# A change to a kernel

A Trainium2 kernel in raw Bass. Each change is traced through the code before it is run; then its result is given, and at the end why.

## The inputs

From the reference program:

~~~python
kernel_name = 'mk_seq_preln_d4_jaxref_r8_6b16f7'
~~~

The reference program's inputs, by name, type and shape:

~~~text
L0_attn_x: float32 [8, 512, 128]
L0_attn_Wq: float32 [128, 128]
L0_attn_Wk: float32 [128, 64]
L0_attn_Wv: float32 [128, 64]
L0_attn_memory: float32 [64, 64]
L0_attn_memory_norm: float32 [64]
L0_attn_memory_weight: float32 [1]
L0_ffn_gate_v: float32 [8, 128]
L0_ffn_gate_g: float32 [8]
L0_ffn_gate_b: float32 [8]
L0_ffn_w1_v: float32 [8, 512, 128]
L0_ffn_w1_g: float32 [8, 512]
L0_ffn_b1: float32 [8, 512]
L0_ffn_w2_v: float32 [8, 128, 512]
L0_ffn_w2_g: float32 [8, 128]
L0_ffn_b2: float32 [8, 128]
L1_attn_qK: float32 [128, 128]
L1_attn_qV: float32 [128, 128]
L1_attn_kK: float32 [128, 128]
L1_attn_kV: float32 [128, 128]
L1_attn_vK: float32 [128, 128]
L1_attn_vV: float32 [128, 128]
L1_attn_pK: float32 [128, 128]
L1_attn_pV: float32 [128, 128]
L1_attn_fK: float32 [512, 128]
L1_attn_fV: float32 [512, 128]
L1_ffn_Wg: float32 [128, 6]
L1_ffn_bg: float32 [6]
L1_ffn_W1: float32 [6, 128, 256]
L1_ffn_b1: float32 [6, 256]
L1_ffn_W2: float32 [6, 256, 128]
L1_ffn_b2: float32 [6, 128]
L2_attn_fw_in_w: float32 [512, 128]
L2_attn_fw_conv_w: float32 [256, 1, 4]
L2_attn_fw_conv_b: float32 [256]
L2_attn_fw_xproj_w: float32 [40, 256]
L2_attn_fw_dt_w: float32 [256, 8]
L2_attn_fw_dt_b: float32 [256]
L2_attn_fw_Alog: float32 [256, 16]
L2_attn_fw_Dp: float32 [256]
L2_attn_fw_out_w: float32 [128, 256]
L2_attn_bw_in_w: float32 [512, 128]
L2_attn_bw_conv_w: float32 [256, 1, 4]
L2_attn_bw_conv_b: float32 [256]
L2_attn_bw_xproj_w: float32 [40, 256]
L2_attn_bw_dt_w: float32 [256, 8]
L2_attn_bw_dt_b: float32 [256]
L2_attn_bw_Alog: float32 [256, 16]
L2_attn_bw_Dp: float32 [256]
L2_attn_bw_out_w: float32 [128, 256]
L2_attn_proj_w: float32 [128, 256]
L2_attn_proj_b: float32 [128]
L2_attn_ln_w: float32 [128]
L2_attn_ln_b: float32 [128]
L2_ffn_gate_W: float32 [128, 8]
L2_ffn_W1: float32 [8, 128, 64]
L2_ffn_b1: float32 [8, 64]
L2_ffn_W2: float32 [8, 64, 128]
L2_ffn_b2: float32 [8, 128]
L2_ffn_Ws1: float32 [128, 64]
L2_ffn_bs1: float32 [64]
L2_ffn_Ws2: float32 [64, 128]
L2_ffn_bs2: float32 [128]
L2_ffn_route_scale: float32 []
L3_attn_Wq: float32 [128, 128]
L3_attn_Wk: float32 [128, 128]
L3_attn_Wv: float32 [128, 128]
L3_ffn_gate_w: float32 [16, 128]
L3_ffn_expert_bias: float32 [16]
L3_ffn_w_gate: float32 [16, 128, 128]
L3_ffn_w_up: float32 [16, 128, 128]
L3_ffn_w_down: float32 [16, 128, 128]
L3_ffn_shared_gate_w: float32 [128, 128]
L3_ffn_shared_up_w: float32 [128, 128]
L3_ffn_shared_down_w: float32 [128, 128]
~~~

## The kernel

This version passes the check below. Parts that the changes do not touch are left out, as marked.

~~~python
from contextlib import ExitStack
import concourse.bass as bass
from concourse import mybir
F32 = mybir.dt.float32
BF16 = mybir.dt.bfloat16
ALU = mybir.AluOpType
ACT = mybir.ActivationFunctionType
AX = mybir.AxisListType
P = 128
NB = 8
L = 512
T = NB * L
NT = T // P
TC = L // P
D = 128
# ... lines 16 to 23 left out
    def __init__(self, eng, sem, base=0):
        self.eng, self.sem, self.value = eng, sem, base
# ... lines 26 to 33 left out
    S.pending, S.clears, S.n_cleared = [], [], len(clears)
# ... lines 35 to 73 left out
def layer_norm(nc, S, src, dst, finish=None):
# ... lines 75 to 77 left out
    S.pending, S.clears, S.primes = [], [], []
# ... lines 79 to 81 left out
    with ExitStack() as ctx:
# ... lines 83 to 90 left out
        mean = ctx.enter_context(nc.psum_tensor(f"ln_mean{call}", [P, 4, L], F32))
        spread = mean
# ... lines 93 to 105 left out
        def _(pe):
# ... lines 107 to 122 left out
            with pe.Fori(0, NB // 2 - 2) as i:
# ... lines 124 to 131 left out
            for c in range(NB):
                pe.wait_ge(S.ln_normed, base + c + 1)
                for t in range(TC):
                    last = nc.tensor.matmul(spread[:, c % 4, t * P:(t + 1) * P], S.sel[:, c * TC + t, :],
# ... lines 136 to 138 left out
        def _(dve):
            for sem, count in primes:
                dve.sem_inc(sem, count)
            with dve.Fori(0, NB) as c:
# ... lines 143 to 147 left out
            nc.vector.tensor_scalar(v[:, :], var[:, :], EPS, None, ALU.add)
# ... lines 149 to 151 left out
            chain(nc.vector.tensor_scalar(v[:, :], v[:, :], -0.5, 1.5, ALU.mult, ALU.add))
# ... lines 153 to 162 left out
            with dve.Fori(0, NB) as c:
                dve.wait_ge(S.ln_spread, base + c + 1)
                nc.vector.tensor_tensor(dst[:, chunk(c)], dst[:, chunk(c)], slot(spread, c, 4),
# ... lines 166 to 170 left out
        def _(act):
            with act.Fori(0, NB // 2) as i:
# ... lines 173 to 185 left out
def gates(nc, S, f, h):
    E, EG, K, kind = f.E, f.EG, f.K, f.kind
    with ExitStack() as ctx:
# ... lines 189 to 207 left out
        def wide(col):
            return col[:, :].rearrange("p (t o) -> p t o", o=1).to_broadcast([P, NT, E])
        def rows(vec):
            return vec.rearrange("p (o e) -> p o e", o=1).to_broadcast([P, NT, E])
# ... lines 212 to 229 left out
        def _(act):
# ... lines 231 to 236 left out
            for c in range(NB):
                act.wait_ge(f.turned_done, c + 1)
                nc.scalar.activation(f.gates_b[:, c * L:(c + 1) * L],
                                     turned[:, c % 2, :, :].rearrange("p t n -> p (t n)"),
                                     ACT.Copy).then_inc(f.turned_copied, 1)
# ... lines 242 to 245 left out
        def _(dve):
# ... lines 247 to 251 left out
            if kind in ("mask", "softmax"):
                step(nc.vector.tensor_tensor(key[:, :, :], logits[:, :, :], rows(f.router_bias), ALU.add))
# ... lines 254 to 256 left out
            else:
                dve.wait_ge(f.score_done, 1)
                step(nc.vector.tensor_tensor(key[:, :, :], score[:, :, :], rows(f.router_bias), ALU.add))
            for e in range(E):
                for lo, hi, op in ((0, e, ALU.is_ge), (e + 1, E, ALU.is_gt)):
                    if hi > lo:
                        last = nc.vector.tensor_tensor(beats[:, :, e, lo:hi], key[:, :, lo:hi],
                                                       key[:, :, e:e + 1].to_broadcast([P, NT, hi - lo]), op)
            step(last)
            step(nc.vector.tensor_reduce(rank[:, :, :], beats[:, :, :, :], AX.X, ALU.add))
            if kind == "mask":
                step(nc.vector.tensor_scalar(gate[:, :, 0:E], rank[:, :, :], float(K), None, ALU.is_lt))
            else:
# ... lines 270 to 278 left out
                step(nc.vector.tensor_reduce(total[:, :], picked[:, :, :], AX.X, ALU.add))
# ... lines 280 to 297 left out
def experts(nc, S, f, h):
    U, R, LAG = len(f.units), 4, 2
# ... lines 300 to 308 left out
    with ExitStack() as ctx:
        hid = ctx.enter_context(nc.psum_tensor(f"{f.name}_hid", [P, 4, L], F32))
        spread = ctx.enter_context(nc.psum_tensor(f"{f.name}_spread", [P, 2, L], F32))
# ... lines 312 to 321 left out
        free = f.multiplied if gated else f.activated
        @block.tensor
        def _(pe):
            with pe.Fori(0, NB) as c:
                for step in range(U + LAG):
# ... lines 327 to 343 left out
                    if step < U and groups[group_of[step]][0] == step:
                        g = group_of[step]
                        pe.wait_ge(f.scaled, U * c + prior_group(g))
                        nc.tensor.matmul(spread[:, g % 2, :], f.units[step].gate, f.gates_b[:, chunk(c)],
# ... lines 348 to 352 left out
        def _(act):
            with act.Fori(0, NB) as c:
# ... lines 355 to 362 left out
        def _(dve):
            def scale(c, u):
# ... lines 365 to 367 left out
                if gated:
                    dve.wait_ge(f.multiplied, U * c + U + u + 1)
# ... lines 370 to 372 left out
                nc.vector.tensor_tensor(s[:, u % R, :], (m if gated else a)[:, u % R, :], spread[:, g % 2, :],
                                        ALU.mult).then_inc(f.scaled, 1)
            with dve.Fori(0, NB) as c:
                for u in range(U):
                    if gated:
                        dve.wait_ge(f.activated, U * c + U + u + 1)
                        nc.vector.tensor_tensor(m[:, u % R, :], a[:, u % R, :], hid[:, 2 * (u % 2) + 1, :],
                                                ALU.mult).then_inc(f.multiplied, 1)
# ... lines 381 to 390 left out
                nc.vector.tensor_tensor(S.x[:, chunk(c)], S.x[:, chunk(c)], y[:, :], ALU.add).then_inc(f.added, 1)
def normalise_weights(nc, S, f):
    E, HT = f.E, 4
    with ExitStack() as ctx:
# ... lines 395 to 431 left out
        def _(dve):
# ... lines 433 to 442 left out
            nc.vector.tensor_tensor(w2, w2, norm2[:, :].rearrange("p (e o d) -> p e o d", e=E, o=1)
                                    .to_broadcast([P, E, HT, D]), ALU.mult).then_inc(f.prep_done, 1)
# ... lines 445 to 463 left out
    s, sem = State(), S.sem
# ... lines 465 to 487 left out
    S.at = s
    S.setup_primes += [(s.maxed, 3), (s.exp_done, 2), (s.pv_done, 2), (s.evacuated, 2)]
def attend(nc, S, a):
# ... lines 491 to 493 left out
    with ExitStack() as ctx:
# ... lines 495 to 526 left out
        def steps(eng, body):
            body(0, True, False, 0)
            body(1, True, True, 1)
            with eng.Fori(1, NB // 2) as i:
# ... lines 531 to 541 left out
        def _(sp):
# ... lines 543 to 589 left out
            with sp.Fori(1, NB // 2 - 1) as i:
# ... lines 591 to 742 left out
        def _(act):
# ... lines 744 to 750 left out
            def evacuate(bb, g):
# ... lines 752 to 754 left out
                nc.scalar.activation(pv_sb[g % 2][:, :], pv[:, :], ACT.Copy).then_inc(s.evacuated, 1)
# ... lines 756 to 805 left out
    s, sem = State(), S.sem
# ... lines 807 to 813 left out
    S.pj = s
    S.setup_primes += [(s.copied, 3), (s.q_parts, 2), (s.k_parts, 2), (s.stored[0], STORES), (s.stored[1], STORES)]
def layer0_project(nc, S, inp, a):
    s, sem = S.pj, S.sem
# ... lines 818 to 822 left out
    with ExitStack() as ctx:
# ... lines 824 to 840 left out
        def _(sp):
# ... lines 842 to 850 left out
            with sp.Fori(0, NB // 2) as i:
# ... lines 852 to 866 left out
        def _(pe):
# ... lines 868 to 890 left out
            with pe.Fori(0, NB // 2 - 1) as i:
# ... lines 892 to 896 left out
        def _(act):
            act.wait_ge(loaded, 16 * 8)
            nc.scalar.activation(S.w_mem[:, :], S.w_mem[:, :], ACT.Sigmoid).then_inc(prepared, 1)
            with act.Fori(0, NB // 2) as i:
                for k in range(2):
# ... lines 902 to 904 left out
                    nc.scalar.activation(qf[k][:, :], q_ps[:, :], ACT.Copy).then_inc(s.copied, 1)
                    act.wait_ge(s.projected, 3 * c + 2)
                    act.wait_ge(s.k_parts, c + 1)
                    nc.scalar.activation(kf[k][:, :], k_ps[0:KV, :], ACT.Copy).then_inc(s.copied, 1)
                    act.wait_ge(s.projected, 3 * c + 3)
                    act.wait_ge(s.stored[k], STORES // 2 * (c - k) + STORES)
                    nc.scalar.activation(vf[k][:, :, :], v_ps[:, :, 0:KV], ACT.Copy).then_inc(s.copied, 1)
# ... lines 912 to 914 left out
        def _(pool):
            with pool.Fori(0, NB // 2) as i:
# ... lines 917 to 928 left out
        def _(dve):
# ... lines 930 to 937 left out
            nc.vector.tensor_scalar(S.w_dot[:, :], S.w_mem[:, :], -1.0, 1.0, ALU.mult, ALU.add)
# ... lines 939 to 947 left out
            def elu(c, base):
                chain = Chain(dve, s.q_step, base)
                dve.wait_ge(expd, c + 1)
                chain(nc.vector.tensor_scalar(sg[:, :], e[:, :], -1.0, 1.0, ALU.mult, ALU.add))
                chain(nc.vector.reciprocal(sg[:, :], sg[:, :]))
                chain(nc.vector.tensor_tensor(sg[:, :], e[:, :], sg[:, :], ALU.mult))
                nc.vector.scalar_tensor_tensor(out=sg[:, :], in0=sg[:, :], scalar=2.0, in1=high[:, :],
                                               op0=ALU.mult, op1=ALU.add).then_inc(sigma, 1)
            def merge(c, base):
# ... lines 957 to 960 left out
                nc.vector.scalar_tensor_tensor(out=S.x[:, chunk(c)], in0=inv[:, :], scalar=S.w_mem[:, 0:1],
                                               in1=S.x[:, chunk(c)], op0=ALU.mult, op1=ALU.add).then_inc(merged, 1)
# ... lines 963 to 969 left out
            with dve.Fori(0, NB // 2 - 1) as i:
# ... lines 971 to 973 left out
def combine(nc, S, a, dst, weight=None):
    sem, nm = S.sem, a.name
    den_loaded, inverse, picked = sem(f"{nm}_den_loaded"), sem(f"{nm}_inverse"), sem(f"{nm}_picked")
    num_loaded = [sem(f"{nm}_num_loaded{k}") for k in range(4)]
    spread, multiplied = sem(f"{nm}_spread"), sem(f"{nm}_multiplied")
    with ExitStack() as ctx:
# ... lines 980 to 986 left out
        def _(sp):
            sp.dma_start(den[:, :], rows[:, DH, :]).then_inc(den_loaded, 16)
            for b in range(NB):
                if b >= 4:
                    sp.wait_ge(multiplied, b - 3)
# ... lines 992 to 1000 left out
        def _(pe):
            pe.wait_ge(picked, 2)
            pe.wait_ge(inverse, 1)
            for b in range(NB):
                if b >= 4:
                    pe.wait_ge(multiplied, b - 3)
                nc.tensor.matmul(inv[:, b % 4, :], pick[:, b, :], den[:, :], start=True, stop=True).then_inc(spread, 1)
        @block.vector
        def _(dve):
            dve.wait_ge(den_loaded, 16)
            nc.vector.reciprocal(den[:, :], den[:, :]).then_inc(inverse, 1)
            for b in range(NB):
                dve.wait_ge(num_loaded[b % 4], 16 * (b // 4 + 1))
                dve.wait_ge(spread, b + 1)
                to = dst[:, b * L:(b + 1) * L]
                if weight is None:
                    nc.vector.tensor_tensor(to, num[:, b % 4, :], inv[:, b % 4, :], ALU.mult).then_inc(multiplied, 1)
                else:
# ... lines 1019 to 1021 left out
                    nc.vector.scalar_tensor_tensor(out=to, in0=num[:, b % 4, :], scalar=weight, in1=to,
                                                   op0=ALU.mult, op1=ALU.add).then_inc(multiplied, 1)
# ... lines 1024 to 1029 left out
    s, sem = State(), S.sem
# ... lines 1031 to 1041 left out
    S.pt = s
    S.setup_primes += [(s.expd, 2), (s.turned, 4), (s.taken, 2), (s.summed, 2), (s.merged, 1)]
def pattention(nc, S, name, src, keys, values, groups, a=None, merge=None):
# ... lines 1045 to 1055 left out
    with ExitStack() as ctx:
# ... lines 1057 to 1075 left out
        if a is not None:
            @block.sync
            def _(sp):
                with sp.Fori(0, NB // 2) as i:
# ... lines 1080 to 1094 left out
        def _(pool):
# ... lines 1096 to 1108 left out
            with pool.Fori(0, NB // 2 - 1) as i:
# ... lines 1110 to 1117 left out
        def _(pe):
            if s.loaded_count:
                pe.wait_ge(s.loaded, s.loaded_count)
            with pe.Fori(0, NB // 2) as i:
# ... lines 1122 to 1160 left out
        def _(act):
            with act.Fori(0, NB // 2) as i:
                for u in range(10):
# ... lines 1164 to 1173 left out
                    if u >= 2:
# ... lines 1175 to 1179 left out
                        nc.scalar.activation(turned[k][:, :, (v % 4) * P:(v % 4 + 1) * P],
                                             tp[:, v % 2, 0:nt * P].rearrange("p (n m) -> p n m", m=P),
                                             ACT.Copy).then_inc(s.taken, 1)
                        if v % 4 == 3 and a is not None:
# ... lines 1184 to 1186 left out
                            nc.scalar.activation(qf[k][:, :], outs[0][:, :], ACT.Copy).then_inc(pj.copied, 1)
                            act.wait_ge(pj.projected, 3 * (pc + c) + 2)
                            act.wait_ge(pj.k_parts, pc + c + 1)
                            nc.scalar.activation(kf[k][:, :], outs[1][:, :], ACT.Copy).then_inc(pj.copied, 1)
                            act.wait_ge(pj.projected, 3 * (pc + c) + 3)
                            act.wait_ge(pj.stored[k], s0 + STORES * i + STORES)
                            nc.scalar.activation(vf[k][:, :], outs[2][:, :], ACT.Copy).then_inc(pj.copied, 1)
        @block.vector
        def _(dve):
# ... lines 1196 to 1210 left out
            with dve.Fori(0, NB // 2) as i:
# ... lines 1212 to 1219 left out
                            merge(dve, 2 * i + k, y)
                    if a is not None and u >= 6:
                        k = u - 6
                        c = 2 * i + k
                        dve.wait_ge(pj.copied, 3 * (pc + c) + 4)
                        dve.wait_ge(pj.stored[k], s0 + STORES * i + STORES)
                        chain = Chain(dve, pj.q_step, pj.q_steps + 3 * c)
                        split3(chain, nc.vector, qf[k][:, :], q_rest[:, :], qp[k]).then_inc(pj.q_parts, 1)
        s.step_base += 16 * NB // 2
def layer1_attention(nc, S, inp):
    a = new_attention(nc, S, "a1", 16, True)
    s = S.pt
    with ExitStack() as ctx:
        def sb(n, shape, dt=F32):
            return ctx.enter_context(nc.sbuf_tensor(f"a1_{n}", shape, dt))
        g = sb("g", [D, T])
        keys, fkeys, pkeys = sb("keys", [D, 3 * P]), sb("fkeys", [D, 4 * P]), sb("pkeys", [D, P])
        values, fvalues, pvalues = sb("values", [P, 3, D]), sb("fvalues", [P, 4, D]), sb("pvalues", [P, D])
        s.loaded = S.sem("a1_loaded")
        loads = [(keys[:, 0:P], inp["a1_qKT"]), (keys[:, P:2 * P], inp["a1_kKT"]), (keys[:, 2 * P:], inp["a1_vKT"]),
                 (values[:, 0, :], inp["L1_attn_qV"]), (values[:, 1, :], inp["L1_attn_kV"]),
                 (values[:, 2, :], inp["L1_attn_vV"]), (pkeys[:, :], inp["a1_pKT"]), (pvalues[:, :], inp["L1_attn_pV"]),
                 (fkeys[:, :], inp["a1_fKT"]), (fvalues[:, :, :], inp["L1_attn_fV"].rearrange("(n p) c -> p n c", p=P))]
        S.pending += [(dst, src, s.loaded) for dst, src in loads]
        s.loaded_count = 16 * len(loads)
        layer_norm(nc, S, S.h, g)
        pattention(nc, S, "a1q", g, keys[:, :], [values[:, n, :] for n in range(3)], [1, 1, 1], a=a)
        attend(nc, S, a)
        combine(nc, S, a, g)
        def merge_inner(dve, c, y):
            nc.vector.tensor_tensor(g[:, chunk(c)], S.h[:, chunk(c)], y[:, :], ALU.add).then_inc(s.merged, 1)
        s.merged_base = 0
        pattention(nc, S, "a1p", g, pkeys[:, :], [pvalues[:, :]], [1], merge=merge_inner)
        layer_norm(nc, S, g, S.h)
        def merge_outer(dve, c, y):
            nc.vector.tensor_tensor(g[:, chunk(c)], g[:, chunk(c)], y[:, :], ALU.add).then_inc(s.merged, 1)
            dve.wait_ge(s.merged, s.merged_base + c + 2)
            nc.vector.tensor_tensor(S.x[:, chunk(c)], S.x[:, chunk(c)], g[:, chunk(c)], ALU.add)
        s.merged_base = NB
        pattention(nc, S, "a1f", S.h, fkeys[:, :], [fvalues[:, n, :] for n in range(4)], [4], merge=merge_outer)
LOG1P = ((1.0091787943684127, 1.1116931889027009), (-0.08503787137606685, 3.273833261641785),
         (-1.43055840539456, 2.7158022586526567), (-2.329466773006516, 0.4346164918572432))
LOG1P_SCALE = 0.0051261021233726485
def layer2_mamba(nc, S, inp):
    sem = S.sem
    INNER, STATES, RANK, TAPS = 2 * D, 16, D // 16, 4
# ... lines 1266 to 1272 stand in the diff
        proj, small = sb("proj", [P, H2, D]), sb("small", [P, 3])
        loaded, prepared, stepped, limited = (sem(f"a2_{n}") for n in ("loaded", "prepared", "stepped", "limited"))
        with ExitStack() as inner:
            def si(n, shape, dt=F32):
                return inner.enter_context(nc.sbuf_tensor(f"a2_{n}", shape, dt))
            cols = {}
            width = 0
            for name, n in (("in", 2 * INNER), ("xproj", H2 * (96 + RANK)), ("out", H2 * D), ("dt_b", H2),
                            ("conv_b", H2), ("Dp", H2), ("Alog", H2 * STATES)):
                cols[name] = (width, width + n)
                width += n
            pack = [si(f"pack{d}", [P, width]) for d in range(2)]
            def w(d, name):
                lo, hi = cols[name]
                return pack[d][:, lo:hi]
            taps = [si(f"taps{d}", [P, TAPS, INNER]) for d in range(2)]
            dt_w = [si(f"dt_w{d}", [96 + RANK, INNER]) for d in range(2)]
            diag = [si(f"diag{d}", [P, H2, P]) for d in range(2)]
            neg_a = [si(f"neg_a{d}", [P, H2 * STATES]) for d in range(2)]
            capped_a = [si(f"capped_a{d}", [P, H2, STATES]) for d in range(2)]
            peak = si("peak", [P, H2, 1])
            u, sz, delta = (si(n, [P, 2, H2, L]) for n in ("u", "sz", "delta"))
            soft_t, soft_r = (si(n, [P, H2, L]) for n in ("soft_t", "soft_r"))
            square = si("square", [P, 2, H2, L])
            shifts = si("shifts", [P, len(LOG1P)])
            xp = si("xp", [96 + RANK, L])
# ... lines 1299 to 1304 stand in the diff
            du = inner.enter_context(nc.psum_tensor("a2_du", [P, H2, L], F32))
            drive = inner.enter_context(nc.psum_tensor("a2_drive", [P, H2, L], F32))
            bc_rows = nc.dram_tensor("a2_bc_rows", (2, 2 * STATES, L), F32).ap()
            with nc.Block() as block:
                @block.sync
                def _(sp):
                    for d, (pk, cv, dw) in enumerate(((inp["a2_fw_packT"], inp["a2_fw_convT"], inp["a2_fw_dtT"]),
                                                      (inp["a2_bw_packT"], inp["a2_bw_convT"], inp["a2_bw_dtT"]))):
                        sp.dma_start(pack[d][:, :], pk).then_inc(loaded, 16)
                        sp.dma_start(taps[d][:, :, :].rearrange("p j c -> p (j c)"), across(cv, TAPS * INNER)
                                     ).then_inc(loaded, 16)
                        sp.dma_start(dt_w[d][96:, :], dw).then_inc(loaded, 16)
                    sp.dma_start(proj[:, :, :].rearrange("p k c -> p (k c)"), inp["a2_projT"]).then_inc(loaded, 16)
                    sp.dma_start(small[:, :], inp["a2_smallT"]).then_inc(loaded, 16)
                @block.vector
                def _(dve):
                    for q, (shift, _) in enumerate(LOG1P):
                        nc.vector.memset(shifts[:, q:q + 1], shift)
                    dve.wait_ge(loaded, 8 * 16)
                    for d in range(2):
                        nc.vector.tensor_scalar(w(d, "Alog"), w(d, "Alog"), 88.0, None, ALU.min).then_inc(limited, 1)
                    for d in range(2):
                        nc.vector.tensor_tensor(
                            taps[d][:, :, :], taps[d][:, :, :],
                            w(d, "in")[:, 0:INNER].rearrange("p (o c) -> p o c", o=1).to_broadcast([P, TAPS, INNER]),
                            ALU.mult)
                        for k in range(H2):
                            nc.vector.tensor_scalar(diag[d][:, k, :], S.ident[:, :], w(d, "Dp")[:, k:k + 1], None,
                                                    ALU.mult)
                        dve.wait_ge(prepared, d + 1)
                        nc.vector.tensor_scalar(neg_a[d][:, :], neg_a[d][:, :], -1.0, None, ALU.mult)
                @block.scalar
                def _(act):
                    act.wait_ge(limited, 2)
                    for d in range(2):
                        nc.scalar.activation(neg_a[d][:, :], w(d, "Alog"), ACT.Exp).then_inc(prepared, 1)
            conv_done, u_done, z_done, sz_done = (sem(f"a2_{n}_done") for n in ("conv", "u", "z", "sz"))
# ... lines 1342 to 1350 stand in the diff
            STEPS_DVE = 5
            def wait(eng, s, value):
                if not isinstance(value, int) or value > 0:
                    eng.wait_ge(s, value)
            def h_of(b, off=0, n=L):
                return S.h[:, bass.ds(b * L + off, n)]
# ... lines 1357 to 1372 stand in the diff
                    last.then_inc(y_done, 1)
            def pe_out(U, d):
                nc.tensor.wait_ge(gated_done, U + 1)
                for k in range(H2):
                    lo = cols["out"][0] + k * D
                    last = nc.tensor.matmul(bank[:, 0, :], pack[d][:, lo:lo + D], gated[:, k, :],
                                            start=(k == 0), stop=(k == H2 - 1))
                last.then_inc(o_summed, 1)
            def pe_project(b, U):
                nc.tensor.wait_ge(o_done, U + 1)
                for d in range(2):
                    last = nc.tensor.matmul(bank[:, 0, :], proj[:, d, :], o[:, d, :], start=(d == 0), stop=(d == 1))
                last.then_inc(p_summed, 1)
            def pe_conv(b, d, k, taps_now=tuple(reversed(range(TAPS)))):
                for j in taps_now:
                    shift = TAPS - 1 - j
                    n = L - shift
                    dst, src = (bank[:, k, shift:L], h_of(b, 0, n)) if d == 0 else (bank[:, k, 0:n], h_of(b, shift, n))
                    last = nc.tensor.matmul(dst, taps[d][:, j, k * P:(k + 1) * P], src,
                                            start=(j == TAPS - 1), stop=(j == 0))
                if taps_now[-1] == 0:
                    last.then_inc(conv_done, 1)
            def pe_z(b, d, V):
                for n, k in enumerate((1, 0)):
                    nc.tensor.wait_ge(u_done, 2 * V + n + 1)
                    nc.tensor.matmul(bank[:, k, :], pack[d][:, INNER + k * P:INNER + (k + 1) * P], h_of(b),
                                     start=True, stop=True).then_inc(z_done, 1)
            def pe_xproj(d, V):
                nc.tensor.wait_ge(sz_done, 2 * V + 1)
                for k in range(H2):
                    lo = cols["xproj"][0] + k * (96 + RANK)
                    last = nc.tensor.matmul(bank[0:96 + RANK, 1, :], pack[d][:, lo:lo + 96 + RANK], u[:, d, k, :],
                                            start=(k == 0), stop=(k == H2 - 1))
                last.then_inc(xproj_done, 1)
            def pe_dpre(d, V):
                nc.tensor.wait_ge(sz_done, 2 * V + 2)
                nc.tensor.wait_ge(xp_copied, V + 1)
                for k in range(H2):
                    nc.tensor.matmul(bank[:, k, :], dt_w[d][96:, k * P:(k + 1) * P], xp[96:, :],
                                     start=True, stop=True).then_inc(dpre_done, 1)
            def pe_unit(b, d, first, last_unit):
                U = 2 * b + d
                nb, nd = (b, 1) if d == 0 else (b + 1, 0)
                for n in range(STATES):
                    if n < TAPS and not last_unit:
                        if n == 0:
                            nc.tensor.wait_ge(soft_read, 2 * U + 2)
# ... lines 1420 to 1422 left out
                    elif not first:
                        pe_gate_sum(U - 1, 1 - d, STATES - LAG + n)
                    if n == 4 and not first:
                        nc.tensor.wait_ge(soft_read, 2 * U + 1)
                        pe_out(U - 1, 1 - d)
                    if n == 5 and not first and d == 0:
                        pe_project(b - 1, U - 1)
                    if last_unit:
                        continue
                    if n == 6:
                        nc.tensor.wait_ge(soft_read, 2 * U + 1)
                        wait(nc.tensor, o_done, U)
                        wait(nc.tensor, p_done, b)
                        pe_conv(nb, nd, 0)
                    if n == 7:
                        pe_z(nb, nd, U + 1)
                    if n == 8:
                        pe_xproj(nd, U + 1)
                    if n == 9:
                        pe_dpre(nd, U + 1)
            def act_silu(d, V):
                for n, k in enumerate((1, 0)):
                    nc.scalar.wait_ge(conv_done, 2 * V + n + 1)
                    nc.scalar.activation(u[:, d, k, :], bank[:, k, :], ACT.Silu, bias=w(d, "conv_b")[:, k:k + 1]
                                         ).then_inc(u_done, 1)
                for n, k in enumerate((1, 0)):
                    nc.scalar.wait_ge(z_done, 2 * V + n + 1)
                    nc.scalar.activation(sz[:, d, k, :], bank[:, k, :], ACT.Silu).then_inc(sz_done, 1)
            def act_copy_xproj(V):
                nc.scalar.wait_ge(xproj_done, V + 1)
                wait(nc.scalar, rows_stored, 16 * V)
                wait(nc.scalar, dpre_done, 2 * V)
                nc.scalar.activation(xp[:, :], bank[0:96 + RANK, 1, :], ACT.Copy).then_inc(xp_copied, 1)
            def act_soft(d, V):
                wait(nc.scalar, delta_done, V)
                for k in range(H2):
                    nc.scalar.wait_ge(dpre_done, 2 * V + k + 1)
                    nc.scalar.activation(soft_t[:, k, :], bank[:, k, :], ACT.Abs, bias=w(d, "dt_b")[:, k:k + 1])
                    nc.scalar.activation(soft_r[:, k, :], bank[:, k, :], ACT.Relu, bias=w(d, "dt_b")[:, k:k + 1]
                                         ).then_inc(soft_read, 1)
                nc.scalar.wait_ge(soft_read, 2 * V + 2)
                nc.scalar.activation(soft_t[:, :, :], soft_t[:, :, :], ACT.Exp, scale=-1.0).then_inc(soft_done, 1)
                nc.scalar.wait_ge(soft_done, V + 1)
            def act_square(V, q):
                wait(nc.scalar, multiplied, len(LOG1P) * V + q - 1)
                nc.scalar.activation(square[:, q % 2, :, :], soft_t[:, :, :], ACT.Square, bias=shifts[:, q:q + 1]
                                     ).then_inc(squared, 1)
            def act_decay(U, d, n):
                wait(nc.scalar, scanned, H2 * (STATES * U + n - 3))
                for k in range(H2):
# ... lines 1473 to 1478 stand in the diff
                nc.scalar.wait_ge(delta_done, U + 1)
                for n in range(STATES):
                    if n == 0:
# ... lines 1482 to 1487 stand in the diff
                                             ).then_inc(p_done, 1)
                    if last_unit:
                        continue
                    if n == 7:
                        act_silu(nd, U + 1)
                    if n == 8:
                        act_copy_xproj(U + 1)
                    if n == 9:
                        act_soft(nd, U + 1)
                    if 10 <= n < 10 + len(LOG1P):
                        act_square(U + 1, n - 10)
            def dve_factor(d, V, q):
                nc.vector.wait_ge(squared, len(LOG1P) * V + q + 1)
                if q == 0:
                    nc.vector.wait_ge(soft_done, V + 1)
                else:
                    nc.vector.wait_ge(multiplied, len(LOG1P) * V + q)
                nc.vector.scalar_tensor_tensor(delta[:, d, :, :], square[:, q % 2, :, :], LOG1P[q][1],
                                               soft_t[:, :, :] if q == 0 else delta[:, d, :, :], ALU.add, ALU.mult
                                               ).then_inc(multiplied, 1)
            def dve_delta(d, V):
                chain = Chain(nc.vector, dve_step, STEPS_DVE * V)
                nc.vector.wait_ge(multiplied, len(LOG1P) * (V + 1))
                chain(nc.vector.scalar_tensor_tensor(delta[:, d, :, :], delta[:, d, :, :], LOG1P_SCALE, soft_r[:, :, :],
                                                     ALU.mult, ALU.add))
                chain(nc.vector.tensor_reduce(peak[:, :, 0], delta[:, d, :, :], AX.X, ALU.max))
                chain(nc.vector.tensor_scalar(peak[:, :, :], peak[:, :, :], 1.0, None, ALU.max))
                chain(nc.vector.reciprocal(peak[:, :, :], peak[:, :, :]))
                chain(nc.vector.tensor_scalar(peak[:, :, :], peak[:, :, :], -2.0 ** 125, None, ALU.mult))
                nc.vector.tensor_tensor(capped_a[d][:, :, :], neg_a[d][:, :].rearrange("p (k n) -> p k n", k=H2),
                                        peak[:, :, :].to_broadcast([P, H2, STATES]), ALU.max).then_inc(delta_done, 1)
            def dve_du(d, V):
                nc.vector.wait_ge(delta_done, V + 1)
                wait(nc.vector, drive_done, H2 * STATES * V)
                nc.vector.tensor_tensor(du[:, :, :], delta[:, d, :, :], u[:, d, :, :], ALU.mult).then_inc(du_done, 1)
            def dve_drive(U, n):
                s, pair = STATES * U + n, n // 2
                if n == 0:
# ... lines 1526 to 1531 stand in the diff
                                            ).then_inc(drive_done, 1)
            def dve_scan(U, d, n, between=lambda: None):
                s = STATES * U + n
                nc.vector.wait_ge(decay_done, s + 1)
                wait(nc.vector, g_used, s - 7)
                way = slice(None) if d == 0 else slice(None, None, -1)
                for k in range(H2):
                    nc.vector.wait_ge(drive_done, H2 * s + k + 1)
                    nc.vector.tensor_tensor_scan(g[:, n % 8, k, way], decay[:, n % 4, k, way],
                                                 drive[:, k, way], 0.0, ALU.mult, ALU.add).then_inc(scanned, 1)
                    if k == 0:
                        between()
            def dve_gated(U, d):
                nc.vector.wait_ge(y_done, U + 1)
                wait(nc.vector, o_summed, U)
                nc.vector.tensor_tensor(gated[:, :, :], y[:, :, :], sz[:, d, :, :], ALU.mult).then_inc(gated_done, 1)
            def dve_o(b, d, U):
                nc.vector.wait_ge(o_summed, U + 1)
                wait(nc.vector, p_summed, b)
                nc.vector.tensor_tensor(o[:, d, :], bank[:, 0, :], h_of(b), ALU.add).then_inc(o_done, 1)
            def dve_unit(b, d, first, last_unit):
                U = 2 * b + d
                nd = 1 - d
                for n in range(STATES):
                    dve_drive(U, n)
                    if n == STATES - 1 and not last_unit:
                        dve_scan(U, d, n, lambda: dve_du(nd, U + 1))
                    else:
                        dve_scan(U, d, n)
                    if n == 2 and not first:
                        dve_gated(U - 1, nd)
                    if n == 4 and not first:
                        dve_o(b if d == 1 else b - 1, nd, U - 1)
                    if last_unit:
                        continue
                    if 10 <= n < 10 + len(LOG1P):
# ... lines 1568 to 1587 stand in the diff
                wait(nc.sync, g_done, STATES * (U - 1))
                nc.sync.dma_start(bc_rows[d], xp[0:2 * STATES, :]).then_inc(rows_stored, 16)
                nc.sync.wait_ge(rows_stored, 16 * (U + 1))
                for pair in range(STATES // 2):
                    wait(nc.sync, g_done, STATES * U + 2 * pair - 6)
                    nc.sync.dma_start(spread[:, pair % 4, :, :].rearrange("p r n -> p (r n)"),
                                      bc_rows[d, 4 * pair:4 * pair + 4, :].rearrange("(o r) n -> o (r n)", o=1)
                                      .to_broadcast([P, 4 * L])).then_inc(spread_loaded[pair % 4], 16)
            block = inner.enter_context(nc.Block())
            @block.sync
            def _(sp):
                for b in range(NB):
                    sp_unit(b, 0)
                    sp_unit(b, 1)
            @block.tensor
            def _(pe):
                pe_conv(0, 0, 1)
                pe_conv(0, 0, 0)
                pe_z(0, 0, 0)
                pe_xproj(0, 0)
                pe_dpre(0, 0)
                pe_unit(0, 0, True, False)
                pe_unit(0, 1, False, False)
                with pe.Fori(0, NB - 2) as i:
                    pe_unit(i + 1, 0, False, False)
                    pe_unit(i + 1, 1, False, False)
                pe_unit(NB - 1, 0, False, False)
                pe_unit(NB - 1, 1, False, True)
                for n in range(STATES - LAG, STATES):
                    pe_gate_sum(UNITS - 1, 1, n)
                pe_out(UNITS - 1, 1)
                pe_project(NB - 1, UNITS - 1)
            @block.scalar
            def _(act):
                act_silu(0, 0)
                act_copy_xproj(0)
                act_soft(0, 0)
                for q in range(len(LOG1P)):
                    act_square(0, q)
                act_unit(0, 0, True, False)
                act_unit(0, 1, False, False)
                with act.Fori(0, NB - 2) as i:
                    act_unit(i + 1, 0, False, False)
                    act_unit(i + 1, 1, False, False)
                act_unit(NB - 1, 0, False, False)
                act_unit(NB - 1, 1, False, True)
                act.wait_ge(p_summed, NB)
                nc.scalar.activation(out_of(NB - 1), bank[:, 0, :], ACT.Identity, bias=small[:, 0:1]).then_inc(p_done, 1)
            @block.vector
            def _(dve):
                for q in range(len(LOG1P)):
                    dve_factor(0, 0, q)
                dve_delta(0, 0)
                dve_du(0, 0)
                dve_unit(0, 0, True, False)
                dve_unit(0, 1, False, False)
                with dve.Fori(0, NB - 2) as i:
                    dve_unit(i + 1, 0, False, False)
                    dve_unit(i + 1, 1, False, False)
                dve_unit(NB - 1, 0, False, False)
                dve_unit(NB - 1, 1, False, True)
                dve_gated(UNITS - 1, 1)
# ... lines 1650 to 1660 stand in the diff
            dve.wait_ge(stepped, c + 1)
            nc.vector.tensor_scalar(S.x[:, chunk(c)], S.x[:, chunk(c)], small[:, 2:3], None, ALU.add)
        layer_norm(nc, S, S.h, S.h, finish)
def layer3_attention(nc, S, inp):
    sem = S.sem
    scale = float(D) ** -0.5
    with ExitStack() as ctx:
        def sb(n, shape, dt=F32):
            return ctx.enter_context(nc.sbuf_tensor(f"a3_{n}", shape, dt))
        wq, wk, wv = sb("wq", [D, D]), sb("wk", [D, D]), sb("wv", [D, D])
        q, km, v = sb("q", [P, NB, L]), sb("km", [P, NB, L]), sb("v", [P, NB, L])
        attn = sb("attn", [P, NB, TC, L])
        loaded, h_copied, projected, copied = sem("a3_loaded"), sem("a3_h"), sem("a3_projected"), sem("a3_copied")
        cleared = sem("a3_cleared")
        with ExitStack() as inner:
            hc = [inner.enter_context(nc.sbuf_tensor(f"a3_hc{k}", [P, L], F32)) for k in range(2)]
            bank = inner.enter_context(nc.psum_tensor("a3_bank", [P, 6, L], F32))
            block = inner.enter_context(nc.Block())
            @block.sync
            def _(sp):
                for w, name in ((wq, inp["a3_WqT"]), (wk, inp["a3_WkT"]), (wv, inp["a3_WvT"])):
                    sp.dma_start(w[:, :], name).then_inc(loaded, 16)
            @block.gpsimd
            def _(pool):
                with pool.Fori(0, NB // 2) as i:
                    for k in range(2):
                        c = 2 * i + k
                        pool.wait_ge(projected, 3 * c + 3)
                        alone(pool, S)
                        nc.gpsimd.tensor_copy(hc[k][:, :], S.h[:, chunk(c)]).then_inc(h_copied, 1)
                nc.gpsimd.memset(attn[:, :, :, :], 1e-9).then_inc(cleared, 1)
            @block.tensor
            def _(pe):
                pe.sem_inc(projected, 6)
                pe.wait_ge(loaded, 48)
                with pe.Fori(0, NB // 2) as i:
                    for k in range(2):
                        c = 2 * i + k
                        pe.wait_ge(copied, 3 * c + 1)
                        nc.tensor.matmul(bank[:, 3 * k, :], wq[:, :], S.h[:, chunk(c)], start=True, stop=True
                                         ).then_inc(projected, 1)
                        pe.wait_ge(h_copied, c + 1)
                        pe.wait_ge(copied, 3 * c + 2)
                        for j in range(TC):
                            last = nc.tensor.matmul(bank[:, 3 * k + 1, j * P:(j + 1) * P], hc[k][:, j::TC], wk[:, :],
                                                    start=True, stop=True)
                        last.then_inc(projected, 1)
# ... lines 1708 to 1713 left out
            def _(act):
                act.sem_inc(copied, 6)
                with act.Fori(0, NB // 2) as i:
                    for k in range(2):
                        c = 2 * i + k
                        for n, dst in enumerate((q, km, v)):
                            act.wait_ge(projected, 3 * c + 6 + n + 1)
                            nc.scalar.activation(dst[:, bass.ds(c, 1), :].rearrange("p o n -> p (o n)"),
                                                 bank[:, 3 * k + n, :], ACT.Copy).then_inc(copied, 1)
# ... lines 1723 to 1726 left out
        with ExitStack() as inner:
# ... lines 1728 to 1732 left out
            def over_batches(col, w):
                return col[:, 0:w].rearrange("p (o w) -> p o w", o=1).to_broadcast([P, NB, w])
# ... lines 1735 to 1749 left out
            def _(dve):
# ... lines 1751 to 1760 left out
                def divide(n):
# ... lines 1762 to 1765 left out
                    chain(nc.vector.tensor_reduce(total[:, 0:w], e[:, n % 2, :, 0:w].rearrange("p b w -> p w b"),
                                                  AX.X, ALU.add))
# ... lines 1768 to 1776 left out
            def _(pool):
                for j in range(TC):
                    pool.wait_ge(divided, [u[0] for u in units].index(j) + 1)
# ... lines 1780 to 1783 left out
        with ExitStack() as inner:
# ... lines 1785 to 1797 left out
            def _(dve):
                for b in range(NB):
                    dve.wait_ge(summed, b + 1)
                    nc.vector.tensor_tensor(S.x[:, b * L:(b + 1) * L], S.x[:, b * L:(b + 1) * L], y[:, b % 4, :],
                                            ALU.add).then_inc(added, 1)
# ... lines 1803 to 1808 left out
def new_mixture(S, name, kind, E, EG, K, func, units, factor=1.0, prep_steps=0):
    sem = S.sem
# ... lines 1811 to 1824 left out
    f.multiplied = sem(f"{name}_multiplied") if func == ACT.Silu and kind == "sigmoid_bias" else None
# ... lines 1826 to 1831 left out
    f.primes = [(s, units) for s in (f.activated, f.multiplied, f.scaled, f.used) if s is not None] + [(f.added, 1)]
    f.n_loads = 0
    return f
def across(src, n, lo=0):
    return src[lo:lo + n].rearrange("(o n) -> o n", o=1).to_broadcast([P, n])
# ... lines 1837 to 1839 left out
def load_b2(S, f, b2, src, E, shared=None):
# ... lines 1841 to 1884 left out
def mixture_2(S, inp, sb):
# ... lines 1886 to 1901 left out
    spread = [S.sel_pair[:, u, :] for u in range(E // 2)] + [S.sel[:, E, :]]
    f.units = [Unit(w1[:, u * P:(u + 1) * P], w2[:, u * D:(u + 1) * D], spread[u], u, bias=b1[:, u:u + 1])
# ... lines 1904 to 1927 left out
def build(nc, inp, out, stages):
    S = State()
    with ExitStack() as ctx:
        def sb(name, shape, dt=F32):
            return ctx.enter_context(nc.sbuf_tensor(name, shape, dt))
        def sem(name):
            handle = nc.alloc_semaphore(name=name)
            handles.append(handle)
            return handle
        handles = []
        S.sem = sem
        S.pending, S.clears, S.primes, S.setup_primes = [], [], [], []
        S.ln_calls = 0
        S.x = sb("x", [D, T])
        S.h = sb("h", [D, T])
        S.ones, S.mean_w, S.eps = sb("ones", [P, P]), sb("mean_w", [P, P]), sb("eps", [P, 1])
        S.ident, S.ident_b = sb("ident", [P, P]), sb("ident_b", [P, P], BF16)
        S.sel, S.sel_pair = sb("sel", [96, SELW, P], BF16), sb("sel_pair", [96, 4, P], BF16)
        S.x_loaded, S.setup_step, S.cleared = sem("x_loaded"), sem("setup_step"), sem("cleared")
        S.stored, S.passed = sem("stored"), sem("passed")
        S.ln_mean, S.ln_centered, S.ln_squared, S.ln_var = (sem(f"ln_{n}") for n in ("mean", "centered", "squared", "var"))
        S.ln_std, S.ln_rstd, S.ln_rows, S.ln_spread = (sem(f"ln_{n}") for n in ("std", "rstd", "rows", "spread"))
        S.ln_normed, S.ln_step, S.ln_turned = sem("ln_normed"), sem("ln_step"), sem("ln_turned")
# ... lines 1951 to 1958 left out
        S.w_mem, S.w_dot = sb("w_mem", [P, 1]), sb("w_dot", [P, 1])
# ... lines 1960 to 1988 left out
        last = ExitStack()
# ... lines 1990 to 2070 left out
~~~

## The check

Each version is built for the chip and then run in the instruction-level simulator with its race detector on. The run must end, and the outputs must be finite and agree with the reference within bounds. A version can fail by a data race, a semaphore race, a deadlock, NaN or inf, wrong values, a read of memory that it has not written, or a refusal by the build. The simulator fills memory that was never written with NaN and refuses most reads of bytes that still belong to an earlier tile. The race detector takes semaphore waits and drains, with what follows from them, as order. Queue order serves between TensorE's matmuls and transposes, except in the row-tile case below; on another engine it does not order a compute instruction's write after an earlier compute instruction's read, whatever the distance. It also counts as data races, when nothing orders them, two engines on one PSUM bank and 32-partition quadrant, reads included; two matmuls from different row tiles of one tiling mode into one bank and quadrant; and two Pool instructions in which different Q7 cores both read or both write the same 16 partitions, the cores being counted from each operand's start partition. A wait on an engine's compute instruction covers its earlier compute instructions. Most reads of SBUF or PSUM bytes last written under another tensor's name are refused, padding included.

## Change 1, to the kernel above

~~~diff
--- before.py
+++ after.py
@@ -1266,7 +1266,7 @@
     H2 = INNER // P
     UNITS = 2 * NB
     LAG = 3
-    PAIRED = (1, 4, 6, 11)
+    BY_POOL = (2, 4, 11, 13, 15)
     with ExitStack() as ctx:
         def sb(n, shape, dt=F32):
             return ctx.enter_context(nc.sbuf_tensor(f"a2_{n}", shape, dt))
@@ -1299,6 +1299,7 @@
             spread = si("spread", [P, 4, 4, L])
             decay = si("decay", [P, 4, H2, L])
             g = si("g", [P, 8, H2, L])
+            du_s, pd = si("du_s", [P, H2, L]), si("pd", [P, 2, H2, L])
             gated, o = si("gated", [P, H2, L]), si("o", [P, 2, L])
             bank = inner.enter_context(nc.psum_tensor("a2_bank", [P, 2, L], F32))
             y = inner.enter_context(nc.psum_tensor("a2_y", [P, H2, L], F32))
@@ -1342,9 +1343,10 @@
             xproj_done, xp_copied, rows_stored = sem("a2_xproj_done"), sem("a2_xp_copied"), sem("a2_rows_stored")
             spread_loaded = [sem(f"a2_spread_loaded{r}") for r in range(4)]
             dpre_done, soft_read, soft_done = sem("a2_dpre_done"), sem("a2_soft_read"), sem("a2_soft_done")
-            squared, multiplied, paired = sem("a2_squared"), sem("a2_multiplied"), sem("a2_paired")
+            squared, multiplied = sem("a2_squared"), sem("a2_multiplied")
             delta_done, du_done, dve_step = sem("a2_delta_done"), sem("a2_du_done"), sem("a2_dve_step")
             decay_done = sem("a2_decay_done")
+            du_pooled, pd_done = sem("a2_du_pooled"), sem("a2_pd_done")
             drive_done, scanned, g_done, g_used = (sem(f"a2_{n}") for n in ("drive_done", "scanned", "g_done", "g_used"))
             y_done, gated_done, o_summed, o_done, p_summed, p_done = (
                 sem(f"a2_{n}") for n in ("y_done", "gated_done", "o_summed", "o_done", "p_summed", "p_done"))
@@ -1357,16 +1359,12 @@
             def out_of(b):
                 return h_of(b)
             def pe_gate_sum(U, d, n):
-                if n in PAIRED:
-                    return
-                if n - 1 in PAIRED:
-                    nc.tensor.wait_ge(paired, len(PAIRED) * U + PAIRED.index(n - 1) + 1)
                 nc.tensor.wait_ge(g_done, STATES * U + n + 1)
                 if n == 0:
                     wait(nc.tensor, gated_done, U)
                 for k in range(H2):
                     last = nc.tensor.matmul(y[:, k, :], S.ident[:, :], g[:, n % 8, k, :], start=(n == 0), stop=False)
-                last.then_inc(g_used, 2 if n - 1 in PAIRED else 1)
+                last.then_inc(g_used, 1)
                 if n == STATES - 1:
                     for k in range(H2):
                         last = nc.tensor.matmul(y[:, k, :], diag[d][:, k, :], u[:, d, k, :], start=False, stop=True)
@@ -1473,6 +1471,13 @@
                     last = nc.scalar.activation(decay[:, n % 4, k, :], delta[:, d, k, :], ACT.Exp,
                                                 scale=capped_a[d][:, k, n:n + 1])
                 last.then_inc(decay_done, 1)
+            def act_drive(U, d, m):
+                i, s = BY_POOL.index(m), STATES * U + m
+                nc.scalar.wait_ge(pd_done, len(BY_POOL) * U + i + 1)
+                for k in range(H2):
+                    nc.scalar.wait_ge(scanned, H2 * (s - 1) + k + 1)
+                    nc.scalar.activation(drive[:, k, :], pd[:, (len(BY_POOL) * d + i) % 2, k, :], ACT.Copy
+                                         ).then_inc(drive_done, 1)
             def act_unit(b, d, first, last_unit):
                 U = 2 * b + d
                 nd = 1 - d
@@ -1482,6 +1487,10 @@
                         act_decay(U, d, 0)
                     if n < STATES - 1:
                         act_decay(U, d, n + 1)
+                    if n - 1 in BY_POOL:
+                        act_drive(U, d, n - 1)
+                    if n == STATES - 1 and n in BY_POOL:
+                        act_drive(U, d, n)
                     if n == 6 and not first and d == 0:
                         nc.scalar.wait_ge(p_summed, b)
                         nc.scalar.activation(out_of(b - 1), bank[:, 0, :], ACT.Identity, bias=small[:, 0:1]
@@ -1526,6 +1535,8 @@
                     nc.vector.wait_ge(du_done, U + 1)
                 if n % 2 == 0:
                     nc.vector.wait_ge(spread_loaded[pair % 4], 16 * (2 * U + pair // 4 + 1))
+                if n in BY_POOL:
+                    return
                 for k in range(H2):
                     wait(nc.vector, scanned, H2 * (s - 1) + k + 1)
                     nc.vector.tensor_tensor(drive[:, k, :], du[:, k, :], spread[:, pair % 4, n % 2, :], ALU.mult
@@ -1568,20 +1579,40 @@
                         dve_factor(nd, U + 1, n - 10)
                     if n == 10 + len(LOG1P):
                         dve_delta(nd, U + 1)
-            def pool_unit(b, d):
+            def pool_drive(U, d, m):
+                i, pair = BY_POOL.index(m), m // 2
+                if i == 0:
+                    nc.gpsimd.wait_ge(du_pooled, U + 1)
+                nc.gpsimd.wait_ge(spread_loaded[pair % 4], 16 * (2 * U + pair // 4 + 1))
+                if i >= 2:
+                    nc.gpsimd.wait_ge(drive_done, H2 * (STATES * U + BY_POOL[i - 2] + 1))
+                else:
+                    wait(nc.gpsimd, drive_done, H2 * (STATES * (U - 1) + BY_POOL[i - 2] + 1))
+                nc.gpsimd.tensor_tensor(pd[:, (len(BY_POOL) * d + i) % 2, :, :], du_s[:, :, :],
+                                        spread[:, pair % 4, m % 2:m % 2 + 1, :].to_broadcast([P, H2, L]),
+                                        ALU.mult).then_inc(pd_done, 1)
+            def pool_du(V, d):
+                nc.gpsimd.wait_ge(delta_done, V + 1)
+                nc.gpsimd.wait_ge(u_done, 2 * V + 2)
+                wait(nc.gpsimd, pd_done, len(BY_POOL) * V)
+                nc.gpsimd.tensor_tensor(du_s[:, :, :], delta[:, d, :, :], u[:, d, :, :], ALU.mult).then_inc(du_pooled, 1)
+            def pool_unit(b, d, last_unit=False):
                 U = 2 * b + d
+                for m in BY_POOL:
+                    if m < 4:
+                        pool_drive(U, d, m)
                 for n in range(STATES):
                     s, pair = STATES * U + n, n // 2
+                    if n == STATES - 1 and not last_unit:
+                        pool_du(U + 1, 1 - d)
                     if n % 2 == 0:
                         nc.gpsimd.wait_ge(spread_loaded[pair % 4], 16 * (2 * U + pair // 4 + 1))
                     nc.gpsimd.wait_ge(scanned, H2 * (s + 1))
                     nc.gpsimd.tensor_tensor(g[:, n % 8, :, :], g[:, n % 8, :, :],
                                             spread[:, pair % 4, 2 + n % 2:3 + n % 2, :].to_broadcast([P, H2, L]),
                                             ALU.mult).then_inc(g_done, 1)
-                    if n - 1 in PAIRED:
-                        nc.gpsimd.wait_ge(g_done, s + 1)
-                        nc.gpsimd.tensor_tensor(g[:, n % 8, :, :], g[:, n % 8, :, :], g[:, (n - 1) % 8, :, :], ALU.add
-                                                ).then_inc(paired, 1)
+                    if n + 4 in BY_POOL:
+                        pool_drive(U, d, n + 4)
             def sp_unit(b, d):
                 U = 2 * b + d
                 nc.sync.wait_ge(xp_copied, U + 1)
@@ -1650,11 +1681,14 @@
                 dve_o(NB - 1, 1, UNITS - 1)
             @block.gpsimd
             def _(pool):
+                pool_du(0, 0)
                 pool_unit(0, 0)
                 pool_unit(0, 1)
-                with pool.Fori(0, NB - 1) as i:
+                with pool.Fori(0, NB - 2) as i:
                     pool_unit(i + 1, 0)
                     pool_unit(i + 1, 1)
+                pool_unit(NB - 1, 0)
+                pool_unit(NB - 1, 1, True)
         def finish(dve, c):
             nc.vector.scalar_tensor_tensor(S.x[:, chunk(c)], S.h[:, chunk(c)], small[:, 1:2], S.x[:, chunk(c)],
                                            ALU.mult, ALU.add).then_inc(stepped, 1)
~~~

### Trace

1. Hunks in order.
- `PAIRED` becomes `BY_POOL = (2, 4, 11, 13, 15)`.
- New SBUF `du_s` [P,2,512] and `pd` [P,2,2,512].
- Semaphore `paired` goes; `du_pooled` and `pd_done` come.
- `pe_gate_sum` runs for every n and increments `g_used` by 1.
- `act_drive` copies `pd` into PSUM `drive`, on `drive_done`; `act_unit` calls it for n-1, and for 15 at n=15.
- `dve_drive` returns early for n in `BY_POOL`.
- Pool gains `pool_drive` and `pool_du`, and loses the pair add.
- The Pool loop runs NB-2 trips, with the last batch peeled.

2. Space. `du_s` adds 4096 B and `pd` 8192 B per partition. Printed layer-2 tensors: proj 1024, pack 8112, taps 8192, dt_w 2048, diag 2048, neg_a and capped_a 512, u/sz/delta 24576, soft 8192, square 8192, xp 2048, spread 32768, decay 16384, g 32768, gated and o 8192, new 12288, and about 36 for small, peak and shifts. That makes about 167380. Then x and h 32768, ones/mean_w/ident 1536, ident_b 256, sel_pair 1024, sel 256·SELW. At SELW=32, which `S.sel[:, c * TC + t, :]` requires at least, sel is 8192, and the sum is about 211160. The Trainium skill's SBUF page gives about 208 KiB usable. SELW and lines 1951 to 1958 are left out, so the total cannot be completed. It fits on printed lines, with under 2 KiB to spare; a residual risk remains.

3. `pe_gate_sum`. The old code counted 2 for a pair, now 1 per n; both give 16 per unit. `dve_scan` waits `g_used` s-7: for n=8 in unit 0 that is 1, meaning g(0) has been consumed, and g slot 0 is the one rewritten. The removed `paired` wait belonged only to the removed add. All 16 states are now added with `start=(n == 0)`, so y's sum is complete.

4. Does the shared `drive_done` stay ordered between two engines? Drive indices 2s+1 and 2s+2 belong to state s. ACT drive(2,0) waits `scanned` ≥ 2·1+0+1=3 in unit 0, which is scan(1,0). On DVE both drive(1,0) and drive(1,1) precede scan(1,0), and a wait on it covers them, so `drive_done` is 4 before ACT adds. In the other direction DVE drive(3,0) follows scan(2,1), which waits `drive_done` ≥ 2·2+2=6, both ACT increments. No two members of `BY_POOL` are adjacent, and 15 is followed by 0 on DVE, whose predecessor scan(15,1) waits for 32 in unit 0. Each value has one possible incrementer.

5. PSUM conflicts. One `drive[:, k, :]` is 512 fp32, one bank. ACT writing k=0 of state 2 may overlap scan(1,1), which reads bank k=1. ACT writing k=1 first waits `scanned` 4, while scan(2,0) reads bank k=0. Separate banks each time. The drive slice's old reader, scan(n-1,k), is exactly what the wait names. Pool's new work reads only SBUF: `du_s`, `spread`, `delta`, `u`. The ACT write is fp32 into PSUM, legal; Pool's broadcast operand has the form its g multiply already uses, with all operands starting at partition 0.

6. The `pd` slots. `(5d + i) % 2` gives 0,1,0,1,0 for d=0 and 1,0,1,0,1 for d=1, then 0 again: strict alternation. Reuse after two: i=2 (m=11) waits drive(2), `drive_done` ≥ 32U+6; i=4 waits drive(11). For i=0, `BY_POOL[-2]`=13 of the previous unit: 2·(16(U-1)+14); for i=1, 15: 32U. At U=0 these are -4 and 0, skipped by `wait`. ACT reads both k halves before that count. In the forward direction ACT waits `pd_done` 5U+i+1, and Pool writes in i order. Reuse and data arrival are both semaphore-ordered.

7. `du_s`, `delta` and `u`. `pool_du(V)` waits `delta_done` V+1, which follows the chained delta write, and `u_done` 2V+2, both halves. Overwriting `du_s` waits `pd_done` 5V, all drives of units below V; `pool_drive` i=0 waits `du_pooled` U+1. Could a later writer overtake Pool's read? `u[:, d]` is next written by `act_silu(d, V+2)` during unit V+1, after ACT waited `pd_done` of unit V, which is issued after `pool_du(V)`. `delta[:, d]` is next written by `dve_factor` in unit V+1 n=10, after scan(2) of V waited on ACT's drive. Both are held transitively.

8. `spread`. SP reloads a slot at `g_done` 16U+2·pair-6, meaning g of both states of pair-4 is done. `pool_drive(m)` is issued before g(m), either at n=m-4 or before the loop for m=2, so that wait covers it. The next DMA on a slot's semaphore cannot come before those g steps, so Pool's `spread_loaded` value is unambiguous. DVE drive(3) and drive(5) keep the even-n wait, as it stands before `return`.

9. Deadlock, ACT side. Drive(2) is issued at n=3 after decay(4), which waits `scanned` 2·(16U+1), scan(0) only. Drive(4) at n=5 follows decay(6), needing scans through 2, which drive(2) already fed. n=6 waits `p_summed`, needing `dve_o` at DVE n=4, after scan(4); drive(4) was issued at ACT n=5. Drive(11) at n=12 precedes square q=2. Square q=3 at n=13 waits factor q=1, at DVE n=11 after scan(11), fed. Drive(13) at n=14 waits scan(12); factor q=2 at DVE n=12 uses the square of ACT n=12. Drive(15) at n=15 waits scan(14). No backward edge.

10. Deadlock, Pool and DVE. `dve_du` inside scan(15) waits `drive_done` 32(U+1), including ACT's drive(15,1), which needs only scan(14,1). `pool_du(U+1)` at n=15 before g(15) waits `delta_done` U+2, produced by DVE n=14. That needs `g_used` only through state 6, and PE's dpre at n=9 needs g through about 6 (lines 1420 to 1422 fall in the elided part). `pool_drive(15)` at n=11 waits drive(11), already implied by g(11). The next unit's m=2 needs pair 1, `g_done` 16(U+1)-4, already past. PE's y completion for unit U needs g(15), while DVE's `dve_gated` comes after scan(2) of the next unit; that scan needs Pool's drive(2), issued right after g(15). The chain advances.

11. Loop ends. Pool runs b=0, then 1..6, then 7; `pool_du` is called for V=0 up front and V=1..15 after, the last unit skipping it. ACT's drive(15) in the last unit stands before `if last_unit: continue`. Counts close: 80 `pd_done`, 16 `du_pooled`, 512 `drive_done`.

12. Weighing. Values are the same products and the copy is fp32. Net one more semaphore; the total is not printed. The riskiest new access is ACT's write of `drive[:, k, :]`, closed by `nc.scalar.wait_ge(scanned, H2 * (s - 1) + k + 1)` together with scan's `drive_done` wait. The only open doubt is SBUF space with the elided SELW. The forecast is a pass.

Verdict before the run: it passes the check (chance of passing: 80 in 100).

### Result

The version passed the check. It also gave the right result on a Trainium2 chip.

## Why change 1 passed

A near version failed with a data race:

~~~text
PsumBankConflict: PSUM bank conflict (core 0): DVE READ(a2_du) and the earlier Activation READ(a2_du) both use PSUM bank 4, partitions 0-31, and nothing orders them: the earlier instruction is Activation instruction #1360 and engine DVE is only synchronized with Activation instructions through #1357.
Prior Instruction I-16109 : ACT Activation wait:S[a2_du_done]>=1 out=[dt.float32@a2_du_s_set:[[1024, 128], [1, 1024]]] in=[dt.float32@a2_du_set:[[1024, 128], [1, 1024]], 0, 1, 0] func=ActivationFunctionType.Copy  update:S[a2_du_copied]++1
[cut]
~~~

From that version to this one (the hunks that bear on the fault; 5 others are left out):

~~~diff
--- before.py
+++ after.py
@@ -1472,8 +1472,4 @@
                                                 scale=capped_a[d][:, k, n:n + 1])
                 last.then_inc(decay_done, 1)
-            def act_du(U):
-                nc.scalar.wait_ge(du_done, U + 1)
-                wait(nc.scalar, pd_done, len(BY_POOL) * U)
-                nc.scalar.activation(du_s[:, :, :], du[:, :, :], ACT.Copy).then_inc(du_copied, 1)
             def act_drive(U, d, m):
                 i, s = BY_POOL.index(m), STATES * U + m
@@ -1490,5 +1486,4 @@
                     if n == 0:
                         act_decay(U, d, 0)
-                        act_du(U)
                     if n < STATES - 1:
                         act_decay(U, d, n + 1)
@@ -1598,5 +1592,10 @@
                                         spread[:, pair % 4, m % 2:m % 2 + 1, :].to_broadcast([P, H2, L]),
                                         ALU.mult).then_inc(pd_done, 1)
-            def pool_unit(b, d):
+            def pool_du(V, d):
+                nc.gpsimd.wait_ge(delta_done, V + 1)
+                nc.gpsimd.wait_ge(u_done, 2 * V + 2)
+                wait(nc.gpsimd, pd_done, len(BY_POOL) * V)
+                nc.gpsimd.tensor_tensor(du_s[:, :, :], delta[:, d, :, :], u[:, d, :, :], ALU.mult).then_inc(du_pooled, 1)
+            def pool_unit(b, d, last_unit=False):
                 U = 2 * b + d
                 for m in BY_POOL:
~~~

The easiest place to break was the source of `du_s`, the SBUF copy of `du` that Pool multiplies. `du` sits in PSUM, which Pool cannot read.

The near version filled the copy on ACT. `act_du`, called in `act_unit` at n=0, waits `du_done` and runs `nc.scalar.activation(du_s[:, :, :], du[:, :, :], ACT.Copy)`. DVE's `dve_drive` waits for the same `du_done` count and also reads `du`. Nothing orders the two readers. The message names Activation I-16109, with `S[a2_du_done]>=1`, and a DVE read of `a2_du` in bank 4. The DVE instruction is not printed; it is likely the first unit's `drive(0, 0)`.

The rule that two engines' reads of one bank and quadrant conflict is in the stated check, the message and the Trainium skill's PSUM page. That page reports the error measured on trn2 for ScalarE and VectorE reads. The near version's chip behaviour is not run.

The passing version recomputes the product on Pool from SBUF: `nc.gpsimd.tensor_tensor(du_s[:, :, :], delta[:, d, :, :], u[:, d, :, :], ALU.mult)`. It waits `delta_done`, both `u_done` halves and the earlier `pd_done`. In the printed lines only DVE touches `du`. ACT's remaining new PSUM access, writing `drive`, is fenced by `scanned` and by the scan's `drive_done` wait.

The trace in hindsight. The forecast was right. Steps 5 and 7 decided it: Pool's new work reads only SBUF, and `du_s`, `delta` and `u` are held by waits. The trace never names the `du` bank, where the near version failed; step 12 picks `drive` as the riskiest access.

Step 10 is false in "which needs only scan(14,1)": `act_drive` for 15 also waits `pd_done` ≥ 5U+5. The chain still advances, since Pool issues that drive at n=11.

Step 2's sum was recounted at about 211160 B against about 208 KiB with SELW=32. SELW and some allocations are left out; the result settles that the build fits. Step 10 also rested on left-out lines for PE's progress; the run settles that it ends.

To carry over. When work on a PSUM tensor is shared with another engine, check every reader of each bank and quadrant as well as the writers: two engines waiting on the same producer count are not ordered with each other.
